# A change to a kernel

A Trainium2 kernel in raw Bass. Each change is traced through the code before it is run; then its result is given, and at the end why.

## The inputs

The reference program's inputs, by name, type and shape:

~~~text
x: float32 [4, 512, 256]
ctx_1024: float32 [4, 512, 256]
fside_BxSxS2_0: float32 [4, 512, 512]
mask_BxS2_ik0: int32 [4, 512]
g_xattn: float32 [2]
g_ffn: float32 [2]
L0_xattn_WQ_w: float32 [256, 256]
L0_xattn_WQ_b: float32 [256]
L0_xattn_WK_w: float32 [256, 256]
L0_xattn_WK_b: float32 [256]
L0_xattn_WV_w: float32 [256, 256]
L0_xattn_WV_b: float32 [256]
L0_xattn_WO_w: float32 [256, 256]
L0_xattn_WO_b: float32 [256]
L0_ffn_w_q: float32 [256, 512]
L0_ffn_w_k: float32 [256, 512]
L0_ffn_w_gate: float32 [256, 64]
L0_ffn_value_experts: float32 [8, 8, 256, 64]
L0_ffn_output_experts: float32 [8, 8, 64, 256]
L1_xattn_ln_gamma: float32 [256]
L1_xattn_ln_beta: float32 [256]
L1_xattn_w_q: float32 [256, 1024]
L1_xattn_w_kv: float32 [256, 2048]
L1_xattn_w_out: float32 [1024, 256]
L1_xattn_b_out: float32 [256]
L1_xattn_gate: float32 [1]
L1_ffn_w_q: float32 [2048, 256]
L1_ffn_keys: float32 [8, 64, 2, 128]
L1_ffn_expert_down: float32 [4096, 256]
L1_ffn_expert_up: float32 [4096, 256]
L1_ffn_norm_w: float32 [256]
~~~

## The kernel

This version passes the check below. Parts that the changes do not touch are left out, as marked.

~~~python
from contextlib import ExitStack
import numpy as np
import concourse.bass as bass
from concourse import mybir
F32 = mybir.dt.float32
BF16 = mybir.dt.bfloat16
I32 = mybir.dt.int32
U32 = mybir.dt.uint32
ALU = mybir.AluOpType
ACT = mybir.ActivationFunctionType
AX = mybir.AxisListType
P = 128
B, S, D = 4, 512, 256
QT = S // P
# ... lines 15 to 20 left out
        self.sem = ctx.enter_context(nc.semaphore(name))
# ... lines 22 to 49 left out
        g, qt, j, _ = self.unit(u)
# ... lines 51 to 63 left out
EHI, ELO = 128, 32
def build(nc, a, out):
    with ExitStack() as ctx:
        def sb(name, shape, dt=F32):
            return ctx.enter_context(nc.sbuf_tensor(name, shape, dt))
        def sem(name):
            return ctx.enter_context(nc.semaphore(name))
        banks = ctx.enter_context(nc.psum_tensor("banks", [P, 8, 512], F32))
# ... lines 72 to 75 left out
        m["ident"] = sb("ident", [P, P])
# ... lines 77 to 84 left out
        s = {n: sem(n) for n in ("x_loaded", "identity_made", "wb_loaded",
# ... lines 86 to 89 left out
        m["A.dve_took"] = sem("A_dve_took")
# ... lines 91 to 104 left out
    at = [0]
    region = m[key]
    def take(*shape):
        n = int(np.prod(shape))
        v = region[:, at[0]:at[0] + n]
        at[0] += n
        if len(shape) == 2:
            v = v.rearrange("p (a b) -> p a b", b=shape[1])
        elif len(shape) == 3:
            v = v.rearrange("p (a b c) -> p a b c", b=shape[1], c=shape[2])
        return v
# ... lines 116 to 154 left out
    def __init__(self, nc, ctx, m, name, take, second=None, tiles=QT, xstage=None, staged_used=None, kept=1):
# ... lines 156 to 191 left out
        half, base = self.tiles // 2, 2 * self.tiles
# ... lines 193 to 228 left out
def c_attention(nc, a, m):
    A = C_
    s, v = m["s"], weight_views(m)
    banks, ident, x = m["banks"], m["ident"], m["x"]
# ... lines 233 to 237 left out
    take = carve(m)
    DK, T, PAIR = A.dk, A.tiles, 2
    NS, ON = 4, 12
    STEPS = T * QT
# ... lines 242 to 245 left out
    prob = take(NS * PAIR, S)
    onorm = take(ON, S)
    y, bo = take(2, D), take(D)
    low, rowsum, rinv = take(NS, PAIR), take(NS, PAIR), take(NS, PAIR)
    CW, HALF = 512, P // 2
    with ExitStack() as ctx:
# ... lines 252 to 258 left out
        p_ready, rinv_ready, normed = sig("probs_ready", 2 * STEPS), sig("rinv_ready", STEPS), sig("probs_normalised", STEPS)
        t_made = sig("probs_transposed", 2 * STEPS)
        pt0_ready, pt1_ready = sig("pT_first_ready", STEPS), sig("pT_second_ready", STEPS)
        av_made, on_ready = sig("av_made", T), sig("onorm_ready", T)
# ... lines 263 to 272 left out
        with nc.Block() as block:
# ... lines 274 to 297 left out
            def _(eng):
# ... lines 299 to 345 left out
                def scores(b, t, u, n, i):
# ... lines 347 to 349 left out
                    if n + i >= 2:
                        eng.wait_ge(p_ready.sem, p_ready.at(0, 2 * (n + i - 1)))
# ... lines 352 to 371 left out
                def weigh(b, t):
# ... lines 373 to 380 left out
                    last.then_inc(av_made.sem, 1)
# ... lines 382 to 393 left out
                eng.wait_ge(s["identity_made"], 2)
# ... lines 395 to 479 left out
            def _(eng):
                def spread_probs(n, j):
                    if j == 0:
                        eng.wait_ge(low_ready.sem, low_ready.at(0, n + 1))
                        if n >= NS:
                            eng.wait_ge(t_made.sem, t_made.at(0, 2 * (n - NS + 1)))
                            eng.wait_ge(rinv_ready.sem, rinv_ready.at(0, n - NS + 1))
                    eng.activation(prob[:, n % NS * PAIR + j, :], SB[n % 2][:, j, :], ACT.Exp,
                                   bias=low[:, n % NS, j:j + 1], accum_out=rowsum[:, n % NS, j:j + 1]
                                   ).then_inc(p_ready.sem, 1)
                def take_probs(n):
                    eng.wait_ge(t_made.sem, t_made.at(0, 2 * n + 1))
                    tile, qt = divmod(n, QT)
                    if qt == 0 and tile >= 2:
                        eng.wait_ge(av_made.sem, av_made.at(0, tile - 1))
                    eng.activation(pT[:, tile % 2 * PAIR * QT:(tile % 2 + 1) * PAIR * QT, qt * P:qt * P + HALF],
                                   TB[0].rearrange("p (k q) -> p k q", q=HALF), ACT.Copy).then_inc(pt0_ready.sem, 1)
                def take_values(b, c, kt, bank):
                    eng.wait_ge(v_made.sem, v_made.at(b, c * QT + kt + 1))
                    if c == 1:
                        if b:
                            eng.wait_ge(av_made.sem, av_made.at(b - 1, T))
                    elif b:
                        eng.wait_ge(av_made.sem, av_made.at(b - 1, T // 2))
# ... lines 504 to 512 left out
                def take_out(b, t):
                    eng.wait_ge(av_made.sem, av_made.at(b, t + 1))
                    if b >= 1 and t >= 4:
                        eng.wait_ge(out_made.sem, out_made.at(b - 1, QT))
                    eng.activation(onorm[:, (b * T + t) % ON, :], FB[0], ACT.Copy).then_inc(on_ready.sem, 1)
                for b, t, u, n in bursts():
                    if b == B - 1 and (t, u) == (5, 0):
                        stage_tile(eng, m, 0)
                    if b == B - 1 and (t, u) == (T - 1, 0):
                        eng.wait_ge(e.xt_made.sem, e.xt_made.at(0, 1))
                        for c in range(KC):
                            last = eng.activation(e.xnT[0][:, c, :], FB[1][:, c * P:(c + 1) * P], ACT.Copy,
                                                  scale=m["cols"][:, 8 + c:9 + c])
# ... lines 526 to 563 left out
            def _(eng):
# ... lines 565 to 575 left out
                def take_queries(b, t):
# ... lines 577 to 579 left out
                    eng.tensor_scalar(qT[:, t % 2, :], FB[1], DK ** -0.5, None, ALU.mult).then_inc(q_ready.sem, 1)
                def lowest(n):
                    eng.wait_ge(s_made.sem, s_made.at(0, n + 1))
                    if n >= NS:
                        eng.wait_ge(p_ready.sem, p_ready.at(0, 2 * (n - NS + 1)))
                    eng.tensor_reduce(low[:, n % NS, :], SB[n % 2], AX.X, ALU.max, negate=True).then_inc(low_ready.sem, 1)
                def normalise(n):
                    eng.wait_ge(p_ready.sem, p_ready.at(0, 2 * n + 2))
                    eng.reciprocal(rinv[:, n % NS, :], rowsum[:, n % NS, :]).then_inc(rinv_ready.sem, 1)
                    eng.wait_ge(rinv_ready.sem, rinv_ready.at(0, n + 1))
                    for j in range(PAIR):
                        one = prob[:, n % NS * PAIR + j, :]
                        last = eng.tensor_scalar(one, one, rinv[:, n % NS, j:j + 1], None, ALU.mult)
                    last.then_inc(normed.sem, 1)
                def take_probs(n):
                    eng.wait_ge(t_made.sem, t_made.at(0, 2 * n + 2))
                    tile, qt = divmod(n, QT)
                    if qt == 0 and tile >= 2:
                        eng.wait_ge(av_made.sem, av_made.at(0, tile - 1))
# ... lines 599 to 650 left out
def b_attention(nc, a, m):
    A = B_
    s, v = m["s"], weight_views(m)
    banks, ident, x = m["banks"], m["ident"], m["x"]
# ... lines 655 to 659 left out
    take, wide, spare = carve(m), carve(m, "wc"), carve(m, "wab")
    DK, T, PAIR = A.dk, A.tiles, 2
    HALF = P // 2
    NS, NG = 3, 3
    STEPS, VU, GE = T * QT, QT * HB, A.groups * EB
# ... lines 665 to 671 left out
    prob, pT = take(NS * PAIR, S), take(PAIR, QT, S)
    scaled = take(NG, EB * DK)
    low, rowsum, rinv = take(NS, PAIR), take(NS, PAIR), take(NS, PAIR)
# ... lines 675 to 687 left out
    with ExitStack() as ctx:
# ... lines 689 to 698 left out
        p_ready, rinv_ready, normed = sig("probs_ready", STEPS), sig("rinv_ready", STEPS), sig("probs_gated", STEPS)
        t_made, pt0_ready, pt1_ready = sig("probs_transposed", STEPS), sig("pT_first_ready", STEPS), sig("pT_second_ready", STEPS)
        av_made, ot_ready = sig("av_made", T), sig("onT_ready", T)
# ... lines 702 to 712 left out
        with nc.Block() as block:
            @block.sync
            def _(eng):
                g = A_.groups - 1
                eng.wait_ge(m["A.dve_took"], m["A.multiplied"])
# ... lines 718 to 729 left out
            def _(eng):
# ... lines 731 to 738 left out
                for g in range(A.groups):
# ... lines 740 to 743 left out
                    eng.tensor_copy(pickers[:, g * EB:(g + 1) * EB, :].rearrange("p e (j k) -> p e j k", j=2),
                                    ident[:, g * 2 * EB:(g + 1) * 2 * EB].rearrange("p (j e) -> p e j", j=2)
                                    .unsqueeze(3).to_broadcast([P, EB, 2, DK])).then_inc(consts, 1)
# ... lines 747 to 752 left out
            def _(eng):
# ... lines 754 to 811 left out
                def values(b, units):
                    for n in units:
# ... lines 814 to 825 left out
                        for kc in range(KC):
                            last = eng.matmul(value_bank(b, n), xnT[:, kc, t * P:(t + 1) * P],
                                              w_val[:, kc, h * EB * DK:(h + 1) * EB * DK],
                                              start=(kc == 0), stop=(kc == KC - 1))
                        last.then_inc(val_made.sem, 1)
                def scores(b, t, i, qt, n):
# ... lines 832 to 838 left out
                    for j in range(PAIR):
                        r = slice(j * DK, (j + 1) * DK)
# ... lines 841 to 843 left out
                def turn_probs(qt, n):
# ... lines 845 to 848 left out
                    for j in range(PAIR):
                        for kt in range(qt + 1):
                            for half in range(2):
                                r, at = slice(half * HALF, (half + 1) * HALF), (j * (qt + 1) + kt) * HALF
                                last = eng.transpose(TB[half][:, at:at + HALF],
                                                     prob[r, n % NS * PAIR + j, kt * P:(kt + 1) * P], ident[r, r])
                    last.then_inc(t_made.sem, 1)
                def weigh(b, t):
# ... lines 857 to 869 left out
                    for kt in range(QT):
                        for j in range(PAIR):
                            h = t * PAIR + j
                            last = eng.matmul(FB[j * DK:(j + 1) * DK, kt * P:], vtok[:, kt, h * DK:(h + 1) * DK],
                                              pT[:, j, kt, kt * P:], start=(kt == 0), stop=(kt == QT - 1))
                    last.then_inc(av_made.sem, 1)
# ... lines 876 to 955 left out
            def _(eng):
# ... lines 957 to 962 left out
                def squash_gates(b):
# ... lines 964 to 966 left out
                    eng.activation(gates, FB[:, 0:QT * 64].rearrange("p (a e) -> p a e", e=EB), ACT.Exp, scale=-1.0
# ... lines 968 to 973 left out
                def take_queries(b, t):
# ... lines 975 to 977 left out
                    eng.activation(qT[:, t % 2, :], FB, ACT.Copy, scale=-(DK ** -0.5)).then_inc(q_ready.sem, 1)
# ... lines 979 to 985 left out
                def spread_probs(qt, n):
                    L = P * (qt + 1)
                    eng.wait_ge(low_ready.sem, low_ready.at(0, n + 1))
                    if n >= NS:
                        eng.wait_ge(rinv_ready.sem, rinv_ready.at(0, n - NS + 1))
                    for j in range(PAIR):
                        one = prob[:, n % NS * PAIR + j, 0:L]
                        last = eng.activation(one, one, ACT.Exp, bias=low[:, n % NS, j:j + 1], scale=-1.0,
                                              accum_out=rowsum[:, n % NS, j:j + 1])
                    last.then_inc(p_ready.sem, 1)
                def take_probs(qt, n):
                    eng.wait_ge(t_made.sem, t_made.at(0, n + 1))
                    if n >= QT:
                        eng.wait_ge(av_made.sem, av_made.at(0, n // QT))
# ... lines 1000 to 1002 left out
                def take_out(b, t):
                    eng.wait_ge(av_made.sem, av_made.at(b, t + 1))
# ... lines 1005 to 1037 left out
            def _(eng):
                def pick_experts(b):
                    wide_best = best.unsqueeze(2).to_broadcast([P, VU, EB])
                    wide_rev = rev.unsqueeze(1).to_broadcast([P, VU, EB])
# ... lines 1042 to 1047 left out
                    eng.reciprocal(gates, gates).then_inc(pick.sem, 1)
# ... lines 1049 to 1051 left out
                    eng.tensor_tensor(hit, gates, top.unsqueeze(2).to_broadcast([P, VU, EB]), ALU.is_equal
# ... lines 1053 to 1062 left out
                def scale_values(b, n):
# ... lines 1064 to 1069 left out
                    eng.tensor_tensor(scaled[:, n % NG, :].rearrange("p (k e) -> p k e", e=EB),
                                      value_bank(b, n).rearrange("p (k e) -> p k e", e=EB),
                                      gm[:, t * HB + h, :].unsqueeze(1).to_broadcast([P, DK, EB]), ALU.mult
                                      ).then_inc(val_scaled.sem, 1)
                def sum_values(b, n):
                    h, t = VALUES[n]
                    eng.wait_ge(val_scaled.sem, val_scaled.at(b, n + 1))
                    if n == 0 and b:
                        eng.wait_ge(av_made.sem, av_made.at(b - 1, T))
                    eng.tensor_reduce(vtok[:, t, h * DK:(h + 1) * DK],
# ... lines 1080 to 1087 left out
                def lowest(qt, n):
                    L = P * (qt + 1)
                    eng.wait_ge(s_made.sem, s_made.at(0, n + 1))
                    if n >= NS:
                        eng.wait_ge(t_made.sem, t_made.at(0, n - NS + 1))
                        eng.wait_ge(p_ready.sem, p_ready.at(0, n - NS + 1))
                    for j in range(PAIR):
                        last = eng.tensor_tensor_reduce(prob[:, n % NS * PAIR + j, 0:L], SB[j][:, 0:L], cneg[:, S - L:S],
                                                        1.0, 3.0e38, ALU.add, ALU.min, low[:, n % NS, j:j + 1])
                    last.then_inc(low_ready.sem, 1)
                def gate_probs(b, t, qt, n):
                    L = P * (qt + 1)
                    eng.wait_ge(p_ready.sem, p_ready.at(0, n + 1))
                    eng.reciprocal(rinv[:, n % NS, :], rowsum[:, n % NS, :]).then_inc(rinv_ready.sem, 1)
                    eng.wait_ge(rinv_ready.sem, rinv_ready.at(0, n + 1))
                    for j in range(PAIR):
                        one, h = prob[:, n % NS * PAIR + j, 0:L], t * PAIR + j
                        last = eng.tensor_scalar(one, one, rinv[:, n % NS, j:j + 1],
                                                 top_gate[:, b % 2, qt * HB + h:qt * HB + h + 1], ALU.mult, ALU.mult)
                    last.then_inc(normed.sem, 1)
                def take_probs(qt, n):
                    eng.wait_ge(t_made.sem, t_made.at(0, n + 1))
                    if n >= QT:
                        eng.wait_ge(av_made.sem, av_made.at(0, n // QT))
# ... lines 1112 to 1178 left out
def a_attention(nc, a, m):
    A = A_
    s, v = m["s"], weight_views(m)
    banks, ident, x = m["banks"], m["ident"], m["x"]
    SB, TB = [banks[:, j, :] for j in range(4)], banks[:, 4:6, :]
    OB, MB = banks[:, 6, :], banks[:, 7, :]
    wq, wk, wv, wo, bo = (v["A." + w] for w in ("wq", "wk", "wv", "wo", "bo"))
    gate = m["gates"][:, 0:1]
    take, big1, big2, wide = carve(m), carve(m, "big1"), carve(m, "big2"), carve(m, "wc")
    GH, DK, G, STRIP, HALF = A.group, A.dk, A.groups, A.strip, P // 2
    PER = G * QT
    LAST = B * PER
    ctxT, braw = big2(KC, B * S), big2(QT, S)
    vtok = [big1(QT, A.heads, STRIP) for _ in range(2)]
    onorm, whole = m["A.onorm"], [big1(KC, S), m["A.last_whole"]]
    pT = [wide(GH, QT, 2 * P) for _ in range(2)]
    xstage = take(QT, D)
    prob = take(2, GH, S)
    qs, ks = take(G, S), take(G, S)
    qc, kc_ = take(2, S), take(2, S)
    oT = big1(S)
    rows = [big1(2, S), take(2, S)]
    mm, bt = take(S), take(S)
    xnT = big1(KC, S)
# ... lines 1203 to 1209 stand in the diff
    scale = DK ** -0.5
    OUT_AT = (5, 6, 10, 12)
    def slot(n):
        b, i = divmod(n, PER)
        more = b + 1 < B
        if i % QT == 3:
            return ("mult", (n - 7) // QT) if n >= 7 and (n - 7) // QT < B * G else None
# ... lines 1217 to 1221 left out
            return ("out", b - 1, OUT_AT.index(i))
        if more and i in (2, 13):
            return ("k" if i == 2 else "q", b + 1, 0)
        if more and i in (8, 9):
            return ("x", b + 1, i - 8)
        if more and i in (4, 14):
# ... lines 1228 to 1233 stand in the diff
    MADE = {job: n + 1 for n, job in enumerate(JOBS)}
    ON_ACT = ("x", "v")
    TOOK = {}
    for on_act in (True, False):
        for n, job in enumerate(job for job in JOBS if (job[0] in ON_ACT) == on_act):
            TOOK[job] = n + 1
    with ExitStack() as ctx:
        def sem(name):
            return ctx.enter_context(nc.semaphore("A_" + name))
# ... lines 1243 to 1246 left out
        mask_loaded, bias_loaded = sem("mask_loaded"), [sem(f"bias_loaded_{t}") for t in range(QT)]
        stat_step, root_step, staged = sem("stat_step"), sem("root_step"), sem("xn_staged")
        row_step, fold_step, fold_first = sem("row_step"), sem("fold_step"), sem("fold_first_step")
        ones_made = sem("ones_made")
        job_made, act_took, dve_took = sem("job_made"), sem("act_took"), m["A.dve_took"]
        m["A.multiplied"] = TOOK[("mult", B * G - 1)]
# ... lines 1253 to 1259 stand in the diff
            return (act_took if job[0] in ON_ACT else dve_took), TOOK[job]
        def bank_free(eng, job):
            sem_, count = took(JOBS[MADE[job] - 2])
            eng.wait_ge(sem_, count)
        ROWS, FOLD = 5, 4
        def fold_at(b, t):
            return FOLD * (QT * b + t) if b else FOLD * t
        def fold_rows(eng, b):
# ... lines 1268 to 1270 left out
            if b >= 2:
                eng.wait_ge(dve_took, TOOK[("k", b - 2, 1)])
# ... lines 1273 to 1279 left out
            eng.tensor_scalar(rows[b % 2][:, 1, :], mm, scale, -scale, ALU.mult, ALU.add).then_inc(row_step, 1)
            eng.tensor_scalar(mcol, mzero, -1.0, 1.0, ALU.mult, ALU.add).then_inc(row_step, 1)
        def fold_bias(eng, b, t, done, n, keep, scratch):
# ... lines 1283 to 1286 left out
            if b >= 2:
                eng.wait_ge(low_ready, GH * PER * (b - 1))
# ... lines 1289 to 1309 left out
        with nc.Block() as block:
            @block.sync
            def _(eng):
                tokens = a["x"].rearrange("b (t p) d -> p (b t) d", p=P)
                context = a["ctxT"].rearrange("(c p) n -> p c n", p=P)
                def load_mask(b):
                    if b:
                        eng.wait_ge(row_step, ROWS * b)
                    eng.dma_start(mraw, a["mask"][b].rearrange("(a k) -> a k", a=1).to_broadcast([P, S])).then_inc(mask_loaded, 16)
                    eng.dma_start(mcraw, a["mask.cols"][b]).then_inc(mask_loaded, 16)
                def load_bias(b, t):
                    eng.dma_start(braw[:, t, :], a["bias"][b].rearrange("(t p) k -> p t k", p=P)[:, t, :]
                                  ).then_inc(bias_loaded[t], 16)
                def move(whole, spread, job, b, t):
                    eng.wait_ge(dve_took, TOOK[job])
                    if b:
                        eng.wait_ge(s_made, PER * (b - 1) + 2 * QT * (t + 1))
                    for g in (2 * t, 2 * t + 1):
                        for j in range(GH):
                            if b or g:
                                r = (g % 2 * GH + j) * DK
                                eng.dma_start(spread[STRIP * j:STRIP * j + DK, g, :], whole[r:r + DK, t, :]
                                              ).then_inc(strips[g], 16)
                def compact(b, g):
                    eng.wait_ge(dve_took, TOOK[("mult", G * b + g)])
                    if b >= 2:
                        eng.wait_ge(job_made, MADE[("out", b - 2, QT - 1)])
                    for j in range(GH):
                        r = (g % 2 * GH + j) * DK
                        eng.dma_start(whole[b % 2][r:r + DK, g // 2, :], onorm[STRIP * j:STRIP * j + DK, g % 2, :]
                                      ).then_inc(compacted[g], 16)
                eng.dma_start(x[:, 0:QT, :], tokens[:, 0:QT, :]).then_inc(s["x_first_loaded"], 16)
                eng.dma_start(m["gates"][:, 0:5], a["scalars"].rearrange("(a n) -> a n", a=1).to_broadcast([P, 5])
# ... lines 1343 to 1355 left out
                eng.dma_start(bo, a["L0_xattn_WO_b"].rearrange("(a n) -> a n", a=1).to_broadcast([P, D])).then_inc(wo_loaded, 16)
# ... lines 1357 to 1361 left out
                for b in range(B):
# ... lines 1363 to 1371 left out
                    if b:
                        compact(b - 1, G - 1)
# ... lines 1374 to 1383 left out
            def _(eng):
                def stage_x(b):
                    eng.wait_ge(root_step, ROOT * (b + 1))
                    eng.wait_ge(s["x_loaded"], 16)
                    eng.wait_ge(job_made, MADE[("x", b - 1, 1)])
# ... lines 1389 to 1398 left out
                    for t in range(QT):
                        xt = x[:, b * QT + t, :]
                        eng.tensor_tensor(xt, xt, shift, ALU.add).then_inc(shifted, 1)
                eng.memset(ident[:, :], 0.0).then_inc(s["identity_made"], 1)
                eng.wait_ge(s["identity_made"], 1)
                eng.affine_select(out=ident[:, :], in_=ident[:, :], compare_op=ALU.not_equal, fill=1.0,
# ... lines 1405 to 1410 stand in the diff
                fold_rows(eng, 1)
                for b in range(1, B):
                    find_root(eng, b)
                    stage_x(b)
                    if b == 1:
                        shift_x(0)
# ... lines 1417 to 1424 left out
            def _(eng):
                def keys_first():
                    eng.wait_ge(wk_loaded, 16)
                    eng.wait_ge(ctx_first, 16)
                    for kc in range(KC):
                        for j in range(GH):
                            last = eng.matmul(SB[0][STRIP * j:STRIP * (j + 1), :], wk[:, kc, DK * j:DK * j + STRIP],
                                              ctxT[:, kc, 0:S], start=(kc == 0), stop=(kc == KC - 1))
                    last.then_inc(job_made, 1)
                def queries_first():
                    eng.wait_ge(wq_loaded, 16)
                    eng.wait_ge(act_took, TOOK[("x", 0, 1)])
                    for kc in range(KC):
                        for j in range(GH):
                            last = eng.matmul(SB[3][STRIP * j:STRIP * (j + 1), :], wq[:, kc, DK * j:DK * j + STRIP],
                                              xnT[:, kc, :], start=(kc == 0), stop=(kc == KC - 1))
                    last.then_inc(job_made, 1)
                def turn_x(b, c, bank):
                    eng.wait_ge(staged, QT if b == 0 else QT + b)
                    if b:
                        eng.wait_ge(job_made, MADE[("q", b - 1, 1)])
                        bank_free(eng, ("x", b, c))
                    for t in range(QT):
                        last = eng.transpose(bank[:, t * P:(t + 1) * P], xstage[:, t, c * P:(c + 1) * P], ident[:, :])
                    last.then_inc(job_made, 1)
                def queries(b, t, bank):
                    if bank is MB and b + t:
                        bank_free(eng, ("q", b, t))
                    eng.wait_ge(act_took, TOOK[("x", b, 1)])
# ... lines 1454 to 1456 left out
                    last.then_inc(job_made, 1)
                def keys(b, t, bank):
                    if bank is MB:
# ... lines 1460 to 1465 left out
                    last.then_inc(job_made, 1)
                def values(b, c, bank):
                    if bank is MB:
# ... lines 1469 to 1476 left out
                    last.then_inc(job_made, 1)
                def constant():
                    bank_free(eng, ("const",))
                    eng.wait_ge(cols_loaded, 16)
                    eng.wait_ge(wo_loaded, 32)
                    for kc in range(KC):
# ... lines 1483 to 1497 stand in the diff
                        for g in range(G):
                            eng.wait_ge(compacted[g], 16 * GH * (b + 1))
                    for kc in range(KC):
                        last = eng.matmul(bank[:, 0:D], whole[b % 2][:, kc, t * P:(t + 1) * P], wo[:, kc, :],
                                          start=(kc == 0), stop=(kc == KC - 1))
                    last.then_inc(job_made, 1)
                def keep_busy(bank, times):
                    for _ in range(times):
                        eng.matmul(bank, ident[:, :], m["wab"][:, 0:512], start=True, stop=True)
                def scores(n):
                    b, i = divmod(n, PER)
                    g, qt = divmod(i, QT)
                    if n == 0:
                        eng.wait_ge(dve_took, TOOK[("qg",)])
                    elif qt == 0:
                        eng.wait_ge(strips[g], strips_at(b, g))
                    if n:
                        eng.wait_ge(low_ready, GH * n)
                    for j in range(GH):
                        r = slice(STRIP * j, STRIP * j + DK)
                        last = eng.matmul(SB[j], qs[r, g, qt * P:(qt + 1) * P], ks[r, g, :], start=True, stop=True)
                    last.then_inc(s_made, 1)
                def turn_probs(n, pair):
                    eng.wait_ge(p_ready, GH * n + 2 * pair + 2)
# ... lines 1522 to 1526 left out
                    for j in range(2):
                        for kt in range(QT):
                            for half in range(2):
                                r, at = slice(half * HALF, (half + 1) * HALF), (j * QT + kt) * HALF
                                last = eng.transpose(TB[:, half, at:at + HALF],
                                                     prob[r, n % 2, 2 * pair + j, kt * P:(kt + 1) * P], ident[r, r])
                    last.then_inc(t_made, 1)
                def weigh(p, part):
                    b, g = divmod(p // 2, G)
                    if part == 0:
                        eng.wait_ge(pt_act, 2 * p + 2)
                        eng.wait_ge(pt_dve, 2 * p + 2)
                        if p % 2 == 0 and p:
                            eng.wait_ge(o_taken, p // 2)
                    eng.wait_ge(act_took, TOOK[("v", b, part)])
                    if p == 0:
                        eng.wait_ge(ones_made, 2)
                    for kt in (2 * part, 2 * part + 1):
                        for j in range(GH):
                            last = eng.matmul(OB[STRIP * j:STRIP * (j + 1), p % 2 * 2 * P:(p % 2 + 1) * 2 * P],
                                              vtok[b % 2][:, kt, g * GH + j, :], pT[p % 2][:, j, kt, :],
                                              start=(kt == 0), stop=(kt == QT - 1))
                    last.then_inc(av_made, 1)
                eng.wait_ge(s["identity_made"], 2)
# ... lines 1551 to 1557 left out
                keys(0, 0, OB)
                queries(0, 0, MB)
                for n in range(LAST + 4):
                    b, i = divmod(n, PER)
                    if 1 <= n < LAST:
                        scores(n)
# ... lines 1564 to 1570 stand in the diff
                        keys(b, 1, MB)
                    if i == 2 and b + 1 < B:
                        keys(b + 1, 0, MB)
                    if i == 4 and b + 1 < B:
                        values(b + 1, 0, MB)
                    if n == 5:
                        constant()
                    if i in OUT_AT and 0 < b < B:
                        outputs(b - 1, OUT_AT.index(i), MB)
                    if i in (8, 9) and b + 1 < B:
                        turn_x(b + 1, i - 8, MB)
                    if i == 13 and b + 1 < B:
                        queries(b + 1, 0, MB)
                    if i == 14 and b + 1 < B:
                        values(b + 1, 1, MB)
                    if 5 < n <= LAST and slot(n) is None:
                        sem_, count = took([slot(k) for k in range(n) if slot(k) is not None][-1])
                        eng.wait_ge(sem_, count)
                        keep_busy(MB, 1)
                    if 1 <= n <= LAST:
                        turn_probs(n - 1, 1)
                    if n >= 3 and (n - 3) // 2 < LAST // 2:
                        weigh((n - 3) // 2, (n - 3) % 2)
                    if n > LAST:
                        eng.wait_ge(low_ready, GH * LAST)
                        keep_busy(SB[0], 2)
            @block.scalar
            def _(eng):
                def take_x(b, c, bank):
                    eng.wait_ge(job_made, MADE[("x", b, c)])
                    eng.activation(xnT[:, c, :], bank, ACT.Copy).then_inc(act_took, 1)
                def take_values(b, c, bank):
                    eng.wait_ge(job_made, MADE[("v", b, c)])
                    if b >= 2:
                        eng.wait_ge(av_made, PER * (b - 1))
                    eng.activation(vtok[b % 2][:, 2 * c:2 * c + 2, :, 0:DK],
                                   bank.rearrange("p (t h r) -> p t h r", t=2, r=DK), ACT.Copy).then_inc(act_took, 1)
                def take_pair(n):
                    eng.wait_ge(t_made, 2 * n + 1)
                    if n >= 4 and n % 2 == 0:
                        eng.wait_ge(av_made, n - 2)
                    at = n % 2 * P
                    eng.activation(pT[n // 2 % 2][:, 0:2, :, at:at + P].rearrange("p j k (f q) -> p (j k) f q", f=2),
# ... lines 1614 to 1624 stand in the diff
                        eng.wait_ge(dve_took, TOOK[("mult", g - 1)])
                    eng.activation(oT, OB, ACT.Copy).then_inc(o_taken, 1)
                eng.wait_ge(s["scalars_loaded"], 16)
                eng.activation(m["gates"][:, 0:5], m["gates"][:, 0:5], ACT.Tanh).then_inc(s["scalars_ready"], 1)
                for c in range(KC):
                    take_x(0, c, SB[1 + c])
                for c in range(2):
                    take_values(0, c, TB[:, c, :])
                for n in range(LAST + 4):
                    b, i = divmod(n, PER)
                    if 1 <= n <= LAST:
                        take_pair(n - 1)
                    for j in range(2 if n < LAST else 0):
                        spread_probs(n, j)
                    if i in (8, 9) and b + 1 < B:
                        take_x(b + 1, i - 8, MB)
                    if i in (4, 14) and b + 1 < B:
                        take_values(b + 1, 0 if i == 4 else 1, MB)
                    for j in range(2, GH if n < LAST else 2):
# ... lines 1644 to 1647 left out
            def _(eng):
# ... lines 1649 to 1657 left out
                def take_first(job, out, bank, col, row):
                    eng.wait_ge(job_made, MADE[job])
                    eng.scalar_tensor_tensor(out=out, in0=bank, scalar=m["cols"][:, col:col + 1], in1=rows[0][:, row, :],
                                             op0=ALU.add, op1=ALU.mult).then_inc(dve_took, 1)
                def take_queries(b, t, bank):
                    eng.wait_ge(job_made, MADE[("q", b, t)])
# ... lines 1664 to 1667 left out
                    eng.scalar_tensor_tensor(out=qc[:, t, :], in0=bank, scalar=m["cols"][:, t:t + 1], in1=rows[b % 2][:, 1, :],
                                             op0=ALU.add, op1=ALU.mult).then_inc(dve_took, 1)
                def take_keys(b, t, bank):
                    eng.wait_ge(job_made, MADE[("k", b, t)])
# ... lines 1672 to 1675 left out
                    eng.scalar_tensor_tensor(out=kc_[:, t, :], in0=bank, scalar=m["cols"][:, 2 + t:3 + t], in1=rows[b % 2][:, 0, :],
                                             op0=ALU.add, op1=ALU.mult).then_inc(dve_took, 1)
                def lowest(n, j):
                    b, i = divmod(n, PER)
                    qt = i % QT
                    if j == 0:
                        eng.wait_ge(s_made, n + 1)
                        if n >= 2:
                            eng.wait_ge(t_made, 2 * (n - 2) + 2)
                        if n == 0:
                            eng.wait_ge(fold_first, FOLD)
                        elif i < QT:
# ... lines 1688 to 1704 stand in the diff
                        eng.wait_ge(av_made, n - 2)
                    at = n % 2 * P
                    eng.tensor_copy(pT[n // 2 % 2][:, 2:4, :, at:at + P].rearrange("p j k (f q) -> p (j k) f q", f=2),
                                    TB.rearrange("p f (c q) -> p c f q", q=HALF)).then_inc(pt_dve, 1)
                def add_constant():
                    eng.wait_ge(job_made, MADE[("const",)])
                    eng.wait_ge(wo_loaded, 32)
                    eng.tensor_tensor(shift, MB[:, 0:D], bo, ALU.add).then_inc(dve_took, 1)
                    eng.wait_ge(dve_took, TOOK[("const",)])
                    eng.tensor_scalar(shift, shift, gate, None, ALU.mult).then_inc(shift_step, 2)
                def update(b, t, bank):
                    eng.wait_ge(job_made, MADE[("out", b, t)])
                    eng.wait_ge(shifted, QT * b + t + 1)
                    xt = x[:, b * QT + t, :]
                    eng.scalar_tensor_tensor(out=xt, in0=bank[:, 0:D], scalar=gate, in1=xt, op0=ALU.mult, op1=ALU.add
                                             ).then_inc(dve_took, 1)
# ... lines 1721 to 1732 left out
                eng.wait_ge(cols_loaded, 16)
                eng.wait_ge(row_step, ROWS)
                fold_bias(eng, 0, 0, fold_first, 0, prob[:, 1, 0, :], prob[:, 1, 1, :])
                take_first(("kg",), ks[:, 0, :], SB[0], 11, 0)
                take_first(("qg",), qs[:, 0, :], SB[3], 10, 1)
                for n in range(LAST + 4):
# ... lines 1739 to 1748 stand in the diff
                        take_keys(0, 0, OB)
                        take_queries(0, 0, MB)
                    if i % QT == 3 and n >= 7:
                        normalise((n - 7) // QT)
                    if i == 0 and b < B:
                        take_queries(b, 1, MB)
                    if i == 1 and b < B:
                        take_keys(b, 1, MB)
                    if i == 2 and b + 1 < B:
                        take_keys(b + 1, 0, MB)
                    if n == 5:
                        add_constant()
                    if i in OUT_AT and 0 < b < B:
                        update(b - 1, OUT_AT.index(i), MB)
                    if i == 13 and b + 1 < B:
                        take_queries(b + 1, 0, MB)
# ... lines 1765 to 1770 left out
                    if n >= LAST - 3 and n - LAST + 3 < following.parts:
                        if n == LAST - 3:
                            eng.wait_ge(dve_took, TOOK[("out", 0, QT - 1)])
                            eng.wait_ge(job_made, MADE[("x", B - 1, 1)])
                        following.on_vector(eng, 0, n - LAST + 3)
# ... lines 1776 to 1778 left out
    at = slice(quarter * quart, (quarter + 1) * quart)
    eng.dma_start(m["big1"][:, at], a["D.downT"].rearrange("p a b -> p (a b)")[:, at]
                  ).then_inc(m["s"][f"down_loaded_{quarter}"], 16)
class first_tile:
    def __init__(self, nc, ctx, m):
        def sem(name):
            return ctx.enter_context(nc.semaphore("D_" + name))
# ... lines 1786 to 1792 left out
        self.free = [1792]
# ... lines 1794 to 1804 left out
        last = eng.matmul(bank[:, q * NK:(q + 1) * NK], wq[:, hc, kc * P:(kc + 1) * P], keysT[:, hc, :],
                          start=True, stop=True)
    last.then_inc(m["D"].fold_made, 1)
def stage_tile(eng, m, i):
# ... lines 1809 to 1813 left out
    eng.activation(e.xstage, m["x"][:, i, :], ACT.Identity, scale=e.norm.rstds[b][:, t:t + 1], bias=e.norm.shifts[b][:, t:t + 1]
# ... lines 1815 to 1826 left out
        last = eng.max_index(e.topi[:, hc, :], e.top[:, hc, :], e.sims[:, hc, :])
    last.then_inc(e.step.sem, 1)
def product_key_experts(nc, a, m):
    s = m["s"]
    bank, ident, x = m["bank"], m["ident"], m["x"]
# ... lines 1832 to 1838 left out
    take, wide, spare = carve(m), carve(m, "wc"), carve(m, "wab")
# ... lines 1840 to 1850 left out
    G = [spare(ELO, P), take(ELO, P)]
# ... lines 1852 to 1861 left out
    every_other = ident.rearrange("p (n two) -> p two n", two=2)
    SELECT, PICK = 3, 5
    late, LATE, LATE_FROM = e.norm, 4, 2
    with ExitStack() as ctx:
        def sig(what, per):
            return Signal(nc, ctx, f"D_{what}", per)
        def sem(what):
            return ctx.enter_context(nc.semaphore("D_" + what))
        consts, odd_ready = sem("consts"), sem("odd_ready")
        staged, xt_made, xt_ready, sim_made, sim_ready, step = e.staged, e.xt_made, e.xt_ready, e.sim_made, e.sim_ready, e.step
        STEPS = 43
# ... lines 1873 to 1880 left out
        with nc.Block() as block:
# ... lines 1882 to 1904 left out
            def _(eng):
                def turn_x(i):
                    eng.wait_ge(staged.sem, staged.at(i, 1))
                    for c in range(KC):
                        last = eng.transpose(XP[:, c * P:(c + 1) * P], xstage[:, c * P:(c + 1) * P], ident[:, :])
# ... lines 1910 to 1957 left out
                def spend(i, par, n):
# ... lines 1959 to 1962 left out
                    for j in range(n * NJ, (n + 1) * NJ):
                        last = eng.matmul(UPP[par][:, 0:D], G[par][:, j, :], up[:, j, :],
# ... lines 1965 to 1998 left out
            def _(eng):
                def select(i, par):
                    eng.wait_ge(xt_made.sem, xt_made.at(i, 1))
                    for c in range(KC):
                        last = eng.activation(xnT[par][:, c, :], XP[:, c * P:(c + 1) * P], ACT.Copy,
                                              scale=m["cols"][:, 8 + c:9 + c])
# ... lines 2005 to 2011 left out
                def picks(i):
# ... lines 2013 to 2016 left out
                    eng.activation(keyT, SP[:, 0:2 * NSEL].rearrange("p (f n) -> p f n", n=NSEL).unsqueeze(3)
                                   .to_broadcast([P, 2, NSEL, 2]), ACT.Copy).then_inc(selt_ready.sem, 1)
# ... lines 2019 to 2042 left out
            def _(eng):
# ... lines 2044 to 2049 left out
                def topk(i, part):
# ... lines 2051 to 2062 left out
                    if part == 2:
                        halves = top.rearrange("p (h c) k -> p h c k", c=2)
                        mark(eng.tensor_tensor(pairs.rearrange("p h (a b) -> p h a b", b=TOP),
                                               halves[:, :, 0, :].unsqueeze(3).to_broadcast([P, HD, TOP, TOP]),
                                               halves[:, :, 1, :].unsqueeze(2).to_broadcast([P, HD, TOP, TOP]), ALU.add))
# ... lines 2068 to 2072 left out
                    if part == 3:
# ... lines 2074 to 2082 left out
                        mark(eng.tensor_copy(paf, pa.unsqueeze(2).to_broadcast([P, NSEL, 2])))
                        mark(eng.tensor_copy(pbf, pb.unsqueeze(2).to_broadcast([P, NSEL, 2])))
                    if part == 4:
                        reach()
                        numbers = topf.rearrange("p (h c) k -> p h c k", c=2)
                        for c, place, key in ((0, paf, i1), (1, pbf, i2)):
                            halves = [P, NSEL, TOP // 2, 2]
                            mark(eng.tensor_tensor(eq.rearrange("p n (a two) -> p n a two", two=2),
                                                   place.unsqueeze(2).to_broadcast(halves),
                                                   iota.unsqueeze(1).to_broadcast(halves), ALU.is_equal))
                            reach()
                            e4 = eq.rearrange("p (h k) a -> p h k a", k=TOP)
                            mark(eng.tensor_tensor(e4, e4, numbers[:, :, c, :].unsqueeze(2).to_broadcast([P, HD, TOP, TOP]),
# ... lines 2096 to 2111 left out
                def split_score(i):
                    eng.wait_ge(selt_ready.sem, selt_ready.at(i, 2))
                    for f in range(3):
                        eng.tensor_copy(scT[:, :, f, :], sc.unsqueeze(2).to_broadcast([P, NSEL, 2])).then_inc(split.sem, 1)
# ... lines 2116 to 2119 left out
                def onehots(i, c):
# ... lines 2121 to 2123 left out
                    free = (i, 2 * c - 2) if c >= 2 else (i - 1, 2 * c + 6)
                    if w_made.due(*free):
                        eng.wait_ge(w_made.sem, w_made.at(*free))
# ... lines 2127 to 2221 left out
~~~

## The check

Each version is built for the chip and then run in the instruction-level simulator with its race detector on. The run must end, and the outputs must be finite and agree with the reference within bounds. A version can fail by a data race, a semaphore race, a deadlock, NaN or inf, wrong values, a read of memory that it has not written, or a refusal by the build. The simulator fills memory that was never written with NaN and refuses most reads of bytes that still belong to an earlier tile.

## Change 1, to the kernel above

~~~diff
--- before.py
+++ after.py
@@ -1203,7 +1203,7 @@
     bneg = [big2(QT, S), take(QT, S)]
     mraw, mcraw = big1(S).bitcast(I32), take(QT).bitcast(I32)
     mcol, mzero = take(QT), take(QT)
-    low, rowsum, rinv = take(2, GH), take(2, QT * GH), take(2, QT * GH)
+    low = take(2, GH)
     stats, mv = take(QT, 6), take(QT, 2)
     ve, lnv, rstd, t1, t2 = (take(QT) for _ in range(5))
     shift = take(D)
@@ -1228,6 +1228,7 @@
             return ("v", b + 1, 0 if i == 4 else 1)
         return None
     following = m["B.norm"]
+    sum_rows = v["free"][:, 0:P]
     JOBS = [("kg",), ("x", 0, 0), ("x", 0, 1), ("qg",), ("v", 0, 0), ("v", 0, 1), ("k", 0, 0), ("q", 0, 0)]
     for n in range(LAST + 4):
         JOBS += [slot(n)] if slot(n) is not None else []
@@ -1253,7 +1254,8 @@
         strips = [sem(f"strips_loaded_{g}") for g in range(G)]
         s_made, low_ready, p_ready = sem("scores_made"), sem("low_ready"), sem("probs_ready")
         t_made, pt_act, pt_dve = sem("probs_transposed"), sem("pT_by_scalar"), sem("pT_by_vector")
-        av_made, o_taken, rinv_ready = sem("av_made"), sem("o_taken"), sem("rinv_ready")
+        av_made, o_taken = sem("av_made"), sem("o_taken")
+        inverted = sem("sums_inverted")
         def strips_at(b, g):
             return 128 * (b + 1) if g else 128 * b
         def took(job):
@@ -1405,6 +1407,10 @@
                                   base=0, pattern=[[-1, P]], channel_multiplier=1).then_inc(s["identity_made"], 1)
                 for i in range(2):
                     eng.memset(vtok[i][:, :, :, DK:STRIP], 1.0).then_inc(ones_made, 1)
+                eng.wait_ge(s["identity_made"], 2)
+                eng.tensor_copy(sum_rows.rearrange("p (j r) -> p j r", r=STRIP),
+                                ident.rearrange("p (j r) -> p j r", r=STRIP)[:, :, DK:DK + 1].to_broadcast([P, GH, STRIP])
+                                ).then_inc(ones_made, 1)
                 fold_rows(eng, 0)
                 for t in range(1, QT):
                     fold_bias(eng, 0, t, fold_step, FOLD * (t - 1), mm, bt)
@@ -1483,15 +1489,12 @@
                         last = eng.matmul(MB[:, 0:D], m["cols"][:, 12 + kc:13 + kc].to_broadcast([P, P]), wo[:, kc, :],
                                           start=(kc == 0), stop=(kc == KC - 1))
                     last.then_inc(job_made, 1)
-                def inverses(g):
-                    eng.wait_ge(rinv_ready, g + 1)
+                def sums(g):
+                    eng.wait_ge(o_taken, g + 1)
                     bank_free(eng, ("mult", g))
-                    for qt in range(QT):
-                        for j in range(GH):
-                            last = eng.matmul(MB[STRIP * j:STRIP * (j + 1), qt * P:(qt + 1) * P],
-                                              rinv[:, g % 2, qt * GH + j:qt * GH + j + 1].to_broadcast([P, STRIP]),
-                                              ident[:, :], start=True, stop=True)
-                    last.then_inc(job_made, 1)
+                    if g == 0:
+                        eng.wait_ge(ones_made, 3)
+                    eng.matmul(MB, sum_rows, oT, start=True, stop=True).then_inc(job_made, 1)
                 def outputs(b, t, bank):
                     bank_free(eng, ("out", b, t))
                     if t == 0:
@@ -1564,7 +1567,7 @@
                     if 1 <= n <= LAST:
                         turn_probs(n - 1, 0)
                     if i % QT == 3 and n >= 7:
-                        inverses((n - 7) // QT)
+                        sums((n - 7) // QT)
                     if i == 0 and b < B:
                         queries(b, 1, MB)
                     if i == 1 and b < B:
@@ -1614,11 +1617,8 @@
                                    TB.rearrange("p f (c q) -> p c f q", q=HALF), ACT.Copy).then_inc(pt_act, 1)
                 def spread_probs(n, j):
                     eng.wait_ge(low_ready, GH * n + j + 1)
-                    if n % QT == 0 and n >= 2 * QT:
-                        eng.wait_ge(rinv_ready, n // QT - 1)
-                    one, at = prob[:, n % 2, j, :], n % QT * GH + j
-                    eng.activation(one, one, ACT.Exp, bias=low[:, n % 2, j:j + 1], scale=-1.0,
-                                   accum_out=rowsum[:, n // QT % 2, at:at + 1]).then_inc(p_ready, 1)
+                    one = prob[:, n % 2, j, :]
+                    eng.activation(one, one, ACT.Exp, bias=low[:, n % 2, j:j + 1], scale=-1.0).then_inc(p_ready, 1)
                 def take_o(g):
                     eng.wait_ge(av_made, 4 * (g + 1))
                     if g:
@@ -1688,17 +1688,14 @@
                             eng.wait_ge(fold_step, fold_at(b, qt))
                     eng.tensor_tensor_reduce(prob[:, n % 2, j, :], SB[j], bneg[b % 2][:, qt, :], 1.0, 3.0e38,
                                              ALU.add, ALU.min, low[:, n % 2, j:j + 1]).then_inc(low_ready, 1)
-                def invert(g):
-                    eng.wait_ge(p_ready, GH * QT * (g + 1))
-                    if g >= 2:
-                        eng.wait_ge(dve_took, TOOK[("mult", g - 2)])
-                    eng.reciprocal(rinv[:, g % 2, :], rowsum[:, g % 2, :]).then_inc(rinv_ready, 1)
                 def normalise(g):
                     eng.wait_ge(job_made, MADE[("mult", g)])
                     eng.wait_ge(o_taken, g + 1)
                     if g >= 2:
                         eng.wait_ge(compacted[(g - 2) % G], 16 * GH * ((g - 2) // G + 1))
-                    eng.tensor_tensor(onorm[:, g % 2, :], MB, oT, ALU.mult).then_inc(dve_took, 1)
+                    eng.reciprocal(onorm[:, g % 2, :], MB).then_inc(inverted, 1)
+                    eng.wait_ge(inverted, g + 1)
+                    eng.tensor_tensor(onorm[:, g % 2, :], onorm[:, g % 2, :], oT, ALU.mult).then_inc(dve_took, 1)
                 def take_pair(n):
                     eng.wait_ge(t_made, 2 * n + 2)
                     if n >= 4 and n % 2 == 0:
@@ -1739,10 +1736,6 @@
                     b, i = divmod(n, PER)
                     for j in range(GH if n < LAST else 0):
                         lowest(n, j)
-                        if j == 1 and i % QT == 0 and n >= QT:
-                            invert(n // QT - 1)
-                    if n == LAST:
-                        invert(B * G - 1)
                     if 1 <= n <= LAST:
                         take_pair(n - 1)
                     if n == 0:
~~~

### Trace

1. Hunks in order.
 - Carve: `rowsum` and `rinv` go; `low = take(2, GH)` stays. `stats`, `mv`, `ve` to `t2`, and `shift` move down.
 - `sum_rows = v["free"][:, 0:P]`: a new name on existing memory.
 - Semaphores: `rinv_ready` goes, `inverted` comes.
 - Pool: a wait on `identity_made`, a `tensor_copy` into `sum_rows`, and a third `ones_made` increment.
 - PE: `inverses` (16 matmuls) becomes `sums` (one matmul into MB from `sum_rows` and `oT`), called at the same place.
 - ACT: `spread_probs` loses its `rinv_ready` wait and `accum_out`.
 - DVE: `invert` goes; `normalise` takes a reciprocal of MB into `onorm`, then multiplies by `oT` in place.
 - DVE loop: both `invert` calls go.

2. Constants. SB has four banks and is indexed by `range(GH)`, so GH = 4. OB strips fill 128 partitions, so STRIP = 32. `r = (g % 2 * GH + j) * DK` packs eight heads into 128 rows, so DK = 16. `strips_at` agrees: 8 DMAs of 16 is 128. `G = 4`, `QT = 4`, `PER = 16`, `LAST = 64`.

3. Is the sum present in `oT`? Pool sets `vtok[i][:, :, :, DK:STRIP]` to 1.0, and `take_values` writes only `0:DK`. In `weigh`, the stationary operand is `vtok[b % 2][:, kt, g * GH + j, :]`, 32 columns. OB rows 32j+16 to 32j+31 therefore hold the sum of the exponentials over all keys, accumulated over kt 0 to 3. `take_o` copies all of OB into `oT`. The sum sits in rows 32j+16.

4. Does `sum_rows` select that row? Column (j, r) is `ident[:, 32j+16]`, one-hot at partition 32j+16. The Trainium skill states that a matmul computes `lhsT.T @ rhs`, so MB[(j, r), q] = oT[32j+16, q]. That is the row sum of head j on all 32 rows of its strip. `oT` columns are p%2 halves of 256 queries, the same in MB. `onorm` = `oT` / sum, as `MB * oT` was before. Every MB element is a positive sum, so the reciprocal is finite. Ones rows become about 1, and `compact` reads only DK rows of a strip.

5. Legality. `sums`: M = 128, N = 512 fp32, one whole bank. The reciprocal has one PSUM input and an SBUF output; the multiply has two SBUF inputs, both starting at partition 0. The Pool copy touches SBUF only. `ident.rearrange` is already applied to the same object in `every_other`. The broadcast goes from [P, 4, 1] to [P, 4, 32], and the destination is [P, 4, 32]. These close.

6. Who writes `sum_rows` before the first read? Pool: after `eng.wait_ge(s["identity_made"], 2)` (memset gives 1, affine_select 1) it copies and makes `ones_made` 3. PE at g = 0 waits for `ones_made` 3, and later reads follow on the same engine. Can `eng.wait_ge(ones_made, 2)` at p = 0 be met by the wrong increments? All three come from Pool in queue order, with the copy last, and a Pool instruction completes when all eight cores are done. The skill does say one core may start the next instruction while others still work on the last, but the join on the slowest core makes the third increment no earlier than the second memset's last core, each core taking its instructions in order. The wait closes.

7. Does anything else own `v["free"]` while A runs? `weight_views` is left out, and so is the placement of `m["B.norm"]`, whose `on_vector` starts at n = 61, while `sums` reads up to n = 67. `keep_busy` also reads `m["wab"][:, 0:512]`. No printed line puts a writer in those 128 columns; the point stays unproved.

8. `oT` write after read. `take_o(g)` waits on `dve_took` for ("mult", g-1). That increment follows DVE's wait on `job_made` for ("mult", g-1), which is the `sums(g-1)` matmul. PE's new read and DVE's read are both finished before ACT overwrites. For the other direction, `sums` waits for `o_taken` g+1. It cannot run two ahead, since `take_o(g+1)` needs normalise g.

9. Can the new `o_taken` wait deadlock PE? `sums(g)` runs at n = 4g+7. `take_o(g)` needs `av_made` 4(g+1). Weighs run one per n from 3, so by the end of n = 4g+6 there are 4g+4: enough. At g = 0: n = 3, 4, 5, 6 give 4. At g = 15, n = 67: weighs from 3 to 66 give 64.

10. The wait now precedes `turn_probs(n - 1, 1)`. Does ACT need that turn before `take_o(g)`? The call of `take_o` is in left-out lines. In the passing order `weigh(2g+2, 0)` at n = 4g+7 already waits for `o_taken` g+1, before PE's trip 4g+8, which ACT's `take_pair(4g+7)` needs. So for g below 15 the call comes no later than ACT's trip 4g+7. In that trip ACT's `take_pair(4g+6)` needs `t_made` 8g+13, pair 0, issued before `sums`. `spread_probs(4g+7)` needs `lowest(4g+7)`, which waits on `s_made` 4g+8 (scores earlier in the PE trip) and `t_made` 8g+12 (the previous trip). DVE runs `lowest` before its `take_pair`, which alone needs pair 1. No cycle. For g = 15 no turn follows `sums`, as n = 67 exceeds LAST.

11. `bank_free(eng, ("mult", g))` is the same wait at the same position. For g = 0 the job before is const at n = 5, taken in DVE's trip 5. For g = 1, n = 11, it is the job of trip 10. `job_made` still gains one, so MADE holds. DVE increments `dve_took` only after the multiply, itself behind `inverted` g+1 and so after the MB read; the next job cannot overwrite MB early.

12. DVE in-place pair. The skill warns that the pipeline flush does not make a same-engine read after write safe; `eng.wait_ge(inverted, g + 1)` stands between. The reciprocal's write to `onorm[:, g % 2]` comes after `compacted[(g - 2) % G]`, so the old DMA reads are complete. Slot 0 is reused at g = 2, waiting on `compacted[0]` = 64, four DMAs of 16.

13. What did the removed blocks order? `rowsum` and `rinv` have no printed reader left. `low` slot reuse: `lowest(n)` waits for `t_made` 2(n-2)+2, and PE's pair-1 turn waited for `p_ready` 4(n-2)+4, so ACT has read the bias. `prob` reuse has the same chain. DVE still learns of the last exponentials through `take_pair(63)`. The carve shrinks by 64 floats per partition; `xstage` and `prob` come before it and do not move.

14. The arithmetic, counts and orders close. The riskiest new access is PE's read of `oT` in `sums`, closed ahead by `eng.wait_ge(o_taken, g + 1)` and behind by `take_o`'s wait on ("mult", g-1). What is left is ownership of `v["free"]`, on which no printed line shows a conflict. The forecast is a pass.

Verdict before the run: it passes the check (chance of passing: 80 in 100).

### Result

The version passed the check.

## Why change 1 passed

A near version failed with a data race:

~~~text
RaceCondition: Single-core race (core 0)
READ(ident) without proper synchronization with prior op WRITE(ident) which is Pool instruction #7, but this READ is only synchronized with Pool instructions through #5.
Prior Instruction I-339 :  PL TensorScalarAffineSelect out=[dt.float32@ident_set:[[128, 128], [1, 128]]] in=[R[Pool_val_1065353216_340], dt.float32@ident_set:[[128, 128], [1, 128]]] base=0 pattern=[[-1, 128]] channel_multiplier=1 compare_op=AluOpType.not_equal fill_value=nan  update:S[identity_made]++1
Current Instruction I-344 :  PL TensorCopy out=[dt.float32@wab_set+2304:[[5248, 128], [1, 128]]] in=[dt.float32@ident_set+16:[[128, 128], [32, 4], [0, 32]]]  update:S[A_ones_made]++1
~~~

From that version to this one:

~~~diff
--- before.py
+++ after.py
@@ -1408,4 +1408,5 @@
                 for i in range(2):
                     eng.memset(vtok[i][:, :, :, DK:STRIP], 1.0).then_inc(ones_made, 1)
+                eng.wait_ge(s["identity_made"], 2)
                 eng.tensor_copy(sum_rows.rearrange("p (j r) -> p j r", r=STRIP),
                                 ident.rearrange("p (j r) -> p j r", r=STRIP)[:, :, DK:DK + 1].to_broadcast([P, GH, STRIP])
~~~

The place where it could most easily have broken is the new Pool `tensor_copy` into `sum_rows`. It reads `ident`, which Pool itself has just written with `affine_select`. Before it, Pool has waited only for `eng.wait_ge(s["identity_made"], 1)`, which covers the memset. The added `eng.wait_ge(s["identity_made"], 2)` also covers the `affine_select`, whose increment is the second.

The near version differs by that one line. Its message pairs the read of `ident` by I-344 with the write by I-339, Pool instruction #7, and says that the read is synchronised only through #5. The deciding rule comes from the message: queue order on Pool does not stand in for a semaphore wait on the producer. The kernel before the change had no such Pool copy, so nothing there had to be protected from it. What a chip would do without the line is not run.

Downstream, `sums` at `g == 0` waits for `ones_made` 3, so PE reads a finished `sum_rows`. `o_taken` g+1 covers `oT`. `eng.wait_ge(inverted, g + 1)` stands between the reciprocal into `onorm` and the in-place multiply that reads it.

The trace in hindsight. The forecast was right. Step 6 decided it: it sets the copy after `eng.wait_ge(s["identity_made"], 2)`, but never asks what the copy's own read of `ident` needs, and step 14 ranks `oT` as the riskiest access instead.

Step 11 is false where it says "For g = 1, n = 11, it is the job of trip 10". Trip 10 of b = 0 has no job, since outputs need `0 < b`; the job before is ("x", 1, 1) of trip 9, taken on ACT.

Steps 7 and 10 touched left-out lines. The message puts `sum_rows` at `wab_set+2304`, columns 2304 to 2431, clear of the 512 that `keep_busy` reads. The pass shows no conflict there in the simulator.

To carry over. When a change adds a Pool instruction that reads what an earlier Pool instruction wrote, check that a wait or an explicit drain covers the last writer, and not just an earlier instruction that increments the same semaphore.
